# A change to a kernel

A Trainium2 kernel in raw Bass. Each change is traced through the code before it is run; then its result is given, and at the end why.

## The inputs

The reference program's inputs, by name, type and shape:

~~~text
x: float32 [3125, 256]
src: int32 [50000]
dst: int32 [50000]
edge_weight: float32 [50000]
L0_gnn_fc_w: float32 [3, 256, 256]
L0_gnn_fc_b: float32 [3, 256]
L0_gnn_ch_w: float32 [3, 4, 64, 64]
L0_gnn_ch_b: float32 [3, 4, 64]
L0_gnn_mlp_w: float32 [256, 768]
L0_gnn_mlp_b: float32 [256]
L1_gnn_theta_w: float32 [256, 256]
L1_gnn_theta_b: float32 [256]
L1_gnn_phi_w: float32 [256, 256]
L1_gnn_phi_b: float32 [256]
L2_gnn_W: float32 [256, 256]
L2_gnn_a_left: float32 [8, 32]
L2_gnn_a_right: float32 [8, 32]
L3_gnn_thetas: float32 [3, 256, 256]
L3_gnn_phis: float32 [3, 256, 256]
L3_gnn_gammas: float32 [3, 256]
L3_gnn_betas: float32 [3, 256]
~~~

## The kernel

This version passes the check below. Parts that the changes do not touch are left out, as marked.

~~~python
import concourse.bass as bass
from concourse import mybir
from contextlib import ExitStack, contextmanager
F32 = mybir.dt.float32
BF16 = mybir.dt.bfloat16
F16 = mybir.dt.float16
I32 = mybir.dt.int32
ALU = mybir.AluOpType
ACT = mybir.ActivationFunctionType
AX = mybir.AxisListType
ds = bass.ds
P = 128
N = 3125
E = 50000
D = 256
NT = (N + P - 1) // P
NP = NT * P
LAST = N - (NT - 1) * P
GT = 4
NG = -(-E // (P * GT))
SETS = 6
DEEP = 2 * SETS
ET = NG * GT
# ... lines 24 to 27 left out
LOW = -1e38
HEADS = 8
TW = D + HEADS
RW = D + 2 * HEADS
OB = 4
BT = 2 * GT
NB = ET // BT
LO = 32
HI = -(-(N + 1) // LO)
LAYERS = 3
NODE_UNROLL = 5
EPS = 1e-5
OOB = 60000.0
class Count:
    def __init__(self, eng, sem):
        self.eng, self.sem, self.n, self.turn, self.per, self.at = eng, sem, 0, 0, 0, 0
    def inc(self, ins):
        self.n += 1
        ins.then_inc(self.sem, 1)
        return ins
# ... lines 48 to 51 left out
    def link(self, ins):
        self.inc(ins)
        self.wait()
# ... lines 55 to 62 left out
def pipelined(total, unroll, eng, *steps, flat=False, head=0):
    most = max(lead for _, lead in steps)
    turns = 0 if flat else (total - head - max(most, 3)) // unroll
    def straight(s):
        for fn, lead in steps:
            if 0 <= s + lead < total:
                fn(s + lead, (s + lead) % unroll, (s + lead) // unroll)
    for s in range(-most, head):
        straight(s)
    if turns:
        with eng.Fori(0, turns) as i:
            for j in range(unroll):
                for fn, lead in steps:
                    fn(i * unroll + (head + j + lead), (j + lead) % unroll, i + (head + j + lead) // unroll)
    for s in range(head + turns * unroll, total):
        straight(s)
class Gathered:
    def __init__(self, sem):
        self.sem, self.before = sem, 0
# ... lines 82 to 96 left out
        before, Stage.used = Stage.used, sorted(s.num for s in self.sems)
# ... lines 98 to 109 left out
def build(nc, a, out):
    top = ExitStack()
    Stage.used = []
    with top:
        gathered = [Gathered(top.enter_context(nc.semaphore(f"gathered_{k}"))) for k in range(DEEP)]
        tails = [Gathered(top.enter_context(nc.semaphore(f"tail_{k}"))) for k in range(GT)]
        def sb(name, shape, dt=F32):
            return top.enter_context(nc.sbuf_tensor(name, shape, dt))
        def dram(name, shape, dt=F32):
            return nc.dram_tensor(name, shape, dt).ap()
        def carve(base, *wanted):
            at, made = 0, []
# ... lines 122 to 136 left out
        X = sb("X", [P, NT, D])
        ARENA = sb("ARENA", [P, NT * 3 * RW])
        AGW_BASE = ARENA[:, 0:NT * RW]
        AGW = AGW_BASE.rearrange("p (t d) -> p t d", d=RW)
        AGG = AGW[:, :, 0:D]
# ... lines 142 to 147 left out
        G, = carve(GBASE, ((SETS * GT, TW), F32))
# ... lines 149 to 164 left out
        NST, LOWE = sb("NST", [P, ET]), sb("LOWE", [P, ET])
# ... lines 166 to 171 left out
        before = sb("before", [P, P])
        upto = sb("upto", [P, P])
        iota_b = sb("iota_b", [P, P], BF16)
        iota_h = sb("iota_h", [P, ET], F16)
        GW = sb("GW", [P, LAYERS, 2, D])
        GB = sb("GB", [P, LAYERS, D])
        TURNED = sb("TURNED", [P, (3 * LAYERS + 3) * 2 * D])
        MW, TH1, DF1, W2, TH3, DF3 = carve(TURNED, ((LAYERS, 2, D), F32), *[((2, D), F32)] * 3, *[((LAYERS, 2, D), F32)] * 2)
        WA = sb("WA", [P, 2, 2 * HEADS])
        CHB, MB = sb("CHB", [P, LAYERS, D]), sb("MB", [P, D])
        B1 = sb("B1", [P, D])
        GAMT, BETT = sb("GAMT", [P, 2 * LAYERS]), sb("BETT", [P, 2 * LAYERS])
        DSTF, WE = sb("DSTF", [P, ET]), sb("WE", [P, ET])
        SRCI, BYSRC = sb("SRCI", [P, ET], I32), sb("BYSRC", [P, ET], I32)
        pos = BYSRC[:, :].bitcast(F32)
        dkey_hi = pos
        norm_out, norm_in = sb("norm_out", [P, NT]), sb("norm_in", [P, NT])
# ... lines 189 to 193 left out
        T = dram("table", [NP, D])
# ... lines 195 to 200 left out
        PRC, PAC = (rows[0:EP, :].rearrange("(p c) d -> p c d", c=CHAIN) for rows in (PR, PA))
        count_src, start_src = sb("count_src", [HI, LO]), sb("start_src", [HI, LO])
        count_dst, start_dst, small = (v[0:HI] for v in carve(ROWSUMS, ((LO,), F32), ((LO,), F32), ((LO + 2,), F32)))
        pick, rows_of = sb("pick", [HI, NT]), sb("rows_of", [HI, 4])
        START, CNT, HAS, LASTE, T1, T2_, T3 = range(7)
        CHUNKS = [slice(k, k + NODE_UNROLL) for k in range(0, NT - NODE_UNROLL, NODE_UNROLL)] + [slice(NT - NODE_UNROLL, NT - 1), slice(NT - 1, NT)]
        def one_hot(eng, dst, key, t, n, width):
            return eng.tensor_tensor(dst, key[:, ds(t, n)].unsqueeze(2).broadcast_to([P, n, width]),
                                     iota_b[:, 0:width].unsqueeze(1).broadcast_to([P, n, width]), ALU.is_equal)
        def one_hot_pairs(eng, dst, key, t, n, width, iota2):
            shape = [P, n // 2, width, 2]
            return eng.tensor_tensor(dst, key[:, ds(t, n)].rearrange("p (a b) -> p a b", b=2).unsqueeze(2).broadcast_to(shape),
                                     iota2[:, 0:width, :].unsqueeze(1).broadcast_to(shape), ALU.is_equal)
# ... lines 214 to 216 left out
        def setup():
            whole, part = E // CHAIN, E % CHAIN
            zero, misc, iota2, dst_i, brow_f = carve(
                TURNED, ((4 * ET,), F32), ((2 * RW + 2,), F32), ((HI, 2), BF16), ((ET,), I32), ((P + 1,), F32))
            sent, low_sent = misc[0:1, 0:RW], misc[0:1, RW:RW + D]
            prev_i, prev_f = misc[:, 2 * RW:2 * RW + 1].bitcast(I32), misc[:, 2 * RW + 1:2 * RW + 2]
            pads = slice(P - 32, P)
            key_tmp, iota_i, fc, ch, fcb, fcb_wide, hot, added, XT, TMP, spread, iota_pi = carve(
                WORK, ((2, ET), I32), ((ET,), I32), ((LAYERS * 2, D), F32), ((LAYERS * 2, D), F32), ((LAYERS * 2,), F32),
                ((LAYERS * 2, P), F32), ((2 * HB * (HI + LO),), BF16), ((HB, LO), F32), ((NODE_UNROLL, D), F32),
                ((NODE_UNROLL, D), F32), ((P,), F32), ((1,), I32))
# ... lines 228 to 234 stand in the diff
                         "hot", "made", "held", "summed", "wide", "gw_made", "gw_moved", "chain",
                         "spread", "picked", "rooted", "masks", "xturned", "xt", "product", "scaled", "done", "stored", "row_stored")
                (zeroed, filled, prev_in, padded, blank, src_in, dst_in, w_in, gcn_in, x_in, rest_in, cast_dst,
                 hot_sem, made, held, summed, wide, gw_made, gw_moved, chain,
                 spread_sem, picked, rooted, masks, xturned, xt, product, scaled, done, stored, row_stored) = (st.sem(n) for n in names)
                cols = st.stack.enter_context(nc.psum_tensor("set_cols", [P, 3, 512], F32))
                wide_ps = st.stack.enter_context(nc.psum_tensor("set_wide", [P, 4, 512], F32))
                picked_ps = st.stack.enter_context(nc.psum_tensor("set_pick", [P, 512], F32))
                block = st.block()
                @block.gpsimd
                def _(eng):
                    eng.memset(ident[:, :], 0.0).then_inc(zeroed, 1)
                    eng.memset(ones[:, :], 1.0).then_inc(zeroed, 1)
                    eng.iota(iota_i[:, :], pattern=[[1, ET]], base=0, channel_multiplier=0).then_inc(zeroed, 1)
                    eng.iota(iota_pi, pattern=[[0, 1]], base=0, channel_multiplier=1).then_inc(zeroed, 1)
                    eng.memset(ch, 0.0).then_inc(blank, 1)
                    eng.memset(X[:, NT - 1, :], 0.0).then_inc(blank, 1)
# ... lines 252 to 258 left out
                    eng.memset(spread[0:HI, 0:4 * NT], 0.0).then_inc(zeroed, 1)
                    eng.wait_ge(zeroed, 5)
                    eng.affine_select(out=spread[0:HI, 0:4 * NT], in_=spread[0:HI, 0:4 * NT], compare_op=ALU.not_equal, fill=1.0,
# ... lines 262 to 264 left out
                    eng.memset(low_sent, LOW).then_inc(zeroed, 1)
                    eng.wait_ge(zeroed, 8)
                    eng.memset(sent[0:1, D + HEADS:RW], LOW).then_inc(zeroed, 1)
                    eng.memset(added[0:HI], 0.0).then_inc(summed, 1)
                    with eng.Fori(0, steps) as i:
# ... lines 270 to 273 left out
                def _(eng):
                    def edges(columns, flat, sem):
                        eng.dma_start(columns[0:whole, :], flat[0:whole * CHAIN].rearrange("(p t) -> p t", t=CHAIN)).then_inc(sem, 16)
                        eng.dma_start(columns[whole:whole + 1, 0:part], flat[whole * CHAIN:E].rearrange("(o t) -> o t", o=1)).then_inc(sem, 16)
                    eng.wait_ge(padded, 4)
                    edges(SRCI, a["src"], src_in)
                    edges(dst_i, a["dst"], dst_in)
                    edges(WE, a["edge_weight"], w_in)
                    with nc.allow_non_contiguous_dma("the edge in front of each chain, and a bias across the partitions"):
                        ends = a["dst"][0:whole * CHAIN].rearrange("(p t) -> p t", t=CHAIN)[:, CHAIN - 1:CHAIN]
# ... lines 284 to 298 stand in the diff
                               a["L0_gnn_ch_b"].rearrange("(o l) c d -> o (l c d)", o=1), LAYERS * D)
                    spread_row(MB[:, :], a["L0_gnn_mlp_b"].rearrange("(o d) -> o d", o=1), D)
                    spread_row(B1[:, :], a["L1_gnn_theta_b"].rearrange("(o d) -> o d", o=1), D)
                    with nc.allow_non_contiguous_dma("factors and shifts by feature down the partitions"):
                        eng.dma_start(GAMT[:, :], a["L3_gnn_gammas"].rearrange("l (k p) -> p (l k)", p=P)).then_inc(rest_in, 16)
                        eng.dma_start(BETT[:, :], a["L3_gnn_betas"].rearrange("l (k p) -> p (l k)", p=P)).then_inc(rest_in, 16)
                    eng.wait_ge(zeroed, 9)
                    eng.dma_start(flag_src.rearrange("(p c) o -> p (c o)", p=P), zero[:, 0:ET]).then_inc(row_stored, 16)
                    for h in range(2):
                        eng.dma_start(ERE.rearrange("(p c) h -> p (c h)", p=P)[:, h * 4 * ET:(h + 1) * 4 * ET], zero).then_inc(row_stored, 16)
# ... lines 309 to 322 stand in the diff
                    def count(first, turns):
                        with eng.Fori(0, turns) as i:
                            for b in range(2):
                                n = i * 2 + (first + b)
                                eng.wait_ge(held, n + 1)
                                eng.wait_ge(hot_sem, n * 2 + 2)
                                for k in range(HB):
# ... lines 330 to 339 stand in the diff
                            for k in range(2):
                                last = eng.matmul(wide_ps[:, 2, m * D:m * D + D], fc[:, 2 * l + k, m * P:m * P + P],
                                                  ch[:, 2 * l + k, :], start=k == 0, stop=k == 1)
                        last.then_inc(gw_made, 1)
                        if l:
                            eng.wait_ge(gw_moved, 2 * l)
                        for k in range(2):
# ... lines 347 to 355 stand in the diff
                            eng.wait_ge(filled, 1)
                        if t >= 3:
                            eng.wait_ge(xt, t - 2)
                        for k in range(2):
                            last = eng.transpose(cols[:, t % 3, k * P:(k + 1) * P], X[:, t, k * P:(k + 1) * P], ident[:, :])
                        last.then_inc(xturned, 1)
                    def multiply(t, slot, _):
# ... lines 363 to 376 stand in the diff
                    eng.memset(SRCI[pads, part:ET], N).then_inc(padded, 1)
                    eng.memset(dst_i[pads, part:ET], N).then_inc(padded, 1)
                    eng.memset(WE[pads, part:ET], 0.0).then_inc(padded, 1)
                    eng.memset(prev_i, -1).then_inc(padded, 1)
                    eng.wait_ge(zeroed, 4)
                    c.inc(eng.tensor_copy(iota_p[:, :], iota_pi))
# ... lines 383 to 385 left out
                    eng.wait_ge(padded, 4)
# ... lines 387 to 390 left out
                        c.link(eng.tensor_copy(lo[:, :], key_tmp[:, 1]))
                    split(SRCI[:, :], key_hi, key_lo)
                    def hots(first, turns):
                        with eng.Fori(0, turns) as i:
                            for b in range(2):
                                n = i * 2 + (first + b)
# ... lines 397 to 407 stand in the diff
                    c.link(eng.tensor_reduce(rows_of[:, :], grid.rearrange("p t q -> p q t"), AX.X, ALU.add))
                    eng.wait_ge(summed, steps + 1)
                    c.link(eng.tensor_reduce(count_src[:, :], added[0:HI].rearrange("p t l -> p l t"), AX.X, ALU.add))
                    c.link(spread_counts(c, count_src, spread[0:HI, :].rearrange("p (q l) -> p q l", q=4)))
                    eng.sem_inc(spread_sem, 1)
# ... lines 413 to 424 stand in the diff
                    def finish(t, slot, _):
                        eng.wait_ge(scaled, t + 1)
                        eng.scalar_tensor_tensor(AGG[:, t, :], GB[:, 0, :], norm_out[:, t:t + 1], TMP[:, slot, :],
                                                 ALU.mult, ALU.add).then_inc(done, 1)
                    pipelined(NT, u, eng, (finish, 0), flat=True)
# ... lines 430 to 432 left out
                    c.link(eng.tensor_copy(brow_f, iota_i[:, 0:P + 1]))
                    c.link(eng.tensor_scalar(BROW[:, :], brow_f, float(CHAIN), float(CHAIN), ALU.mult, ALU.add))
                    c.inc(eng.tensor_scalar(key_tmp[:, 1], dst_i, LO - 1, None, ALU.bitwise_and))
                    c.link(eng.tensor_scalar(key_tmp[:, 0], dst_i, LO.bit_length() - 1, None, ALU.arith_shift_right))
                    c.inc(eng.tensor_copy(dkey_hi[:, :], key_tmp[:, 0]))
# ... lines 438 to 446 stand in the diff
                            for b in range(2):
                                n = i * 2 + (first + b)
# ... lines 449 to 468 stand in the diff
                            eng.wait_ge(rooted, 3)
# ... lines 470 to 476 stand in the diff
            c.link(c.eng.tensor_copy(chain, tmp_i))
            c.link(c.eng.scalar_tensor_tensor(place, chain, -float(CHAIN), edge, ALU.mult, ALU.add))
            c.link(c.eng.tensor_scalar(tmp, place, float(CHAIN), None, ALU.is_ge))
            c.link(c.eng.tensor_tensor(chain, chain, tmp, ALU.add))
            c.link(c.eng.scalar_tensor_tensor(place, tmp, -float(CHAIN), place, ALU.mult, ALU.add))
# ... lines 482 to 484 left out
        def node_numbers(c, w):
# ... lines 486 to 505 left out
            c.link(c.eng.tensor_scalar(ALONE[:, w, :], f[:, T1, :], -1.0, -LOW, ALU.add, ALU.mult))
# ... lines 507 to 510 left out
        def numbers_and_weights_beside(st, name):
            names = ("dhot", "dmade", "raw_in", "ph3_in", "ready", "wmade", "wmoved", "chain", "summed", "above", "spread",
                     "picked", "rooted", "over", "reached")
            (dhot, dmade, raw_in, ph3_in, ready, wmade, wmoved, chain, summed, above, spread_sem,
             picked, rooted, over, reached) = (st.sem(f"side_{n}") for n in names)
            hd = st.stack.enter_context(nc.psum_tensor(f"{name}_hd", [P, 512], F32))
            wp = st.stack.enter_context(nc.psum_tensor(f"{name}_wp", [P, 512], F32))
            dhi, dlo, spread, mlp, th1, ph1, w2, B1b, AV, th3 = carve(
                AGW_BASE, ((2, DB, HI), BF16), ((2, DB, LO), BF16), ((2, P), F32), ((2, LAYERS * D), F32),
                ((2, D), F32), ((2, D), F32), ((2, D), F32), ((D,), F32), ((2, D), F32), ((2 * LAYERS, D), F32))
            ph3 = mlp.rearrange("p m (l i) -> p (m l) i", l=LAYERS)
# ... lines 522 to 527 left out
            steps = NT // u
            def chain_step(g):
                return next(((n, w, g - g0) for n, (g0, w) in enumerate(((38, 1), (groups + 7, 0))) if 0 <= g - g0 <= steps + 2), None)
            groups = ET // DB
            TURN = 8
            turns = [(lambda m, k, l=l: mlp[:, m, l * D + k * P:l * D + k * P + P], MW[:, l]) for l in range(LAYERS)]
# ... lines 534 to 536 left out
            turns += [(lambda m, k, l=l: th3[:, 2 * l + m, k * P:k * P + P], TH3[:, l]) for l in range(LAYERS)]
# ... lines 538 to 541 left out
            def on_sync(eng):
                def loads(g, q, turn):
# ... lines 544 to 554 left out
                    if g == TURN + 8:
                        eng.wait_ge(wmoved, LAYERS)
                        eng.dma_start(ph3, a["L3_gnn_phis"].rearrange("l (m p) i -> p (l m) i", p=P)).then_inc(ph3_in, 16)
                return [], [(loads, 0)]
            def on_vector(eng):
# ... lines 560 to 564 left out
                def spread_both(n, count, start):
# ... lines 566 to 570 left out
                    eng.sem_inc(spread_sem, 1)
                def numbers(n, w):
                    eng.wait_ge(picked, n)
                    c.link(eng.tensor_copy(node_f[:, START:CNT + 1, :], wp[:, 0:2 * NT].rearrange("p (k t) -> p k t", k=2)))
                    node_numbers(c, w)
                def chains(n, w, i):
                    done = n * (steps + 1)
                    if i < steps:
                        if i == 0:
                            eng.wait_ge(wmoved, len(turns))
                        if done + i:
                            eng.wait_ge(over, done + i)
# ... lines 583 to 587 left out
                    if i == steps:
                        eng.wait_ge(over, done + steps)
# ... lines 590 to 600 left out
                    if i == steps + 2:
                        eng.wait_ge(over, done + steps + 1)
# ... lines 603 to 605 left out
                def extras(g, q, turn):
# ... lines 607 to 643 left out
                    if g == groups + 6:
                        numbers(2, 0)
                        eng.sem_inc(rooted, 1)
                    if g == groups + 8:
                        eng.wait_ge(rooted, 2)
# ... lines 649 to 655 left out
            def on_tensor(eng):
                def extras(g, q, turn):
# ... lines 658 to 667 left out
                    if g in (35, groups + 4):
                        eng.wait_ge(spread_sem, 1 if g == 35 else 2)
                        for k in range(2):
                            last = eng.matmul(wp[:, k * NT:(k + 1) * NT], spread[0:HI, k, :], pick[:, :], start=True, stop=True)
                        last.then_inc(picked, 1)
                    if chain_step(g) is not None:
                        n, w, i = chain_step(g)
                        done = n * (steps + 1)
                        if i < steps:
                            eng.wait_ge(reached, done + i + 1)
                            for j in range(u):
                                t = i * u + j
                                rows = slice(0, P if t < NT - 1 else HI * LO - (NT - 1) * P)
                                last = eng.matmul(kp[:, 0:2 * (P + 1)], onesb[rows, :], overs[rows, j, :], start=t == 0, stop=t == NT - 1)
                            last.then_inc(over, 1)
                        if i == steps + 1:
                            eng.wait_ge(reached, done + steps + 1)
# ... lines 685 to 687 left out
                    if j is not None:
                        nat = turns[j][0]
                        eng.wait_ge(raw_in, 8 * 16)
                        eng.wait_ge(ready, 2 if j >= len(turns) - LAYERS else 1)
# ... lines 692 to 698 left out
            def on_scalar(eng):
                def extras(g, q, turn):
                    j = turn_of(g - 1)
                    if j is not None:
                        eng.wait_ge(wmade, j + 1)
                        eng.activation(turns[j][1], wp[:, :].rearrange("p (k d) -> p k d", k=2), ACT.Copy).then_inc(wmoved, 1)
                    if g == groups + 7:
                        eng.wait_ge(rooted, 1)
                        eng.activation(norm_in[:, :], norm_in[:, :], ACT.Sqrt).then_inc(rooted, 1)
                return [], [(extras, 0)]
            return dict(flat=True, vector=on_vector, tensor=on_tensor, scalar=on_scalar, sync=on_sync)
        RANKS = ET // RB // 2
        def rank_beside(layer):
            first = (layer - 1) * RANKS
            steps = RANKS
            def beside(st, name):
# ... lines 715 to 720 left out
                def at(phase, fn):
# ... lines 722 to 725 left out
                def on_vector(eng):
# ... lines 727 to 731 left out
                    def places(k, b):
                        eng.wait_ge(met, k + 3)
                        for n in range(RB):
                            eng.scalar_tensor_tensor(rank_tmp[:, n, :], pb[:, n * P:(n + 1) * P], 2.0, upto[:, :],
                                                     ALU.is_equal, ALU.mult, accum_out=rank[:, 0, n:n + 1]).then_inc(passed, 1)
# ... lines 737 to 739 left out
                        eng.tensor_reduce(rank[:, 1, :], sel[:, :, :], AX.X, ALU.add).then_inc(passed, 1)
# ... lines 741 to 763 left out
                def on_scalar(eng):
                    eng.sem_inc(taken, 1)
                    def take(k, b):
                        eng.wait_ge(flipped, k + 1)
                        eng.wait_ge(met, k + 1)
                        eng.activation(rank_t[0:HI, b, 0, :], turned_hot[0:HI, 0, :], ACT.Copy)
                        eng.activation(rank_t[0:LO, b, 1, :], turned_hot[0:LO, 1, :], ACT.Copy)
                        eng.activation(rank_tf[0:HI, b, :], turned_hot[0:HI, 0, :], ACT.Copy).then_inc(taken, 1)
# ... lines 772 to 841 left out
        def node_products(name, stage, w1, out1, w2=None, out2=None, gather=None, table=None, table2=None, scatter=None, marks=None,
# ... lines 843 to 845 left out
            with Stage(nc, name) as st:
                names = ("staged", "turned", "xt", "made", "moved", "done", "chain", "passed", "stored", "selected", "crossed", "mended",
                         "ends_turned", "carried")
                staged, turned, xt, made, moved, done, chain, passed, stored, selected, crossed, mended, ends_turned, carried = (st.sem(n) for n in names)
                got = gathered[0:NT // u]
                if norm is not None:
                    added, aggregated, rooted, factors, apart = (
                        st.sem(n) for n in ("added", "aggregated", "rooted", "factors", "apart"))
# ... lines 854 to 859 left out
                if gather is not None or scatter is not None or marks is not None:
                    @block.gpsimd
                    def _(eng):
                        if gather is not None:
                            rows, index = gather
# ... lines 865 to 870 left out
                        if scatter is not None:
                            source, rows, index = scatter
                            for t in range(NT):
                                eng.wait_ge(done, u + t + 1)
# ... lines 875 to 879 left out
                def _(eng):
                    eng.sem_inc(done, u)
                    def select(t, slot, _):
                        eng.wait_ge(crossed, t + 1)
                        eng.tensor_scalar(SEL[:, slot, :], iota_b[:, :], KJ[:, crossing, ds(t, 1)], None, ALU.is_equal).then_inc(selected, 1)
# ... lines 885 to 890 left out
                    def add_up(t, slot, turn):
# ... lines 892 to 904 left out
                        eng.bn_stats(BS[:, slot, :], tile_of(X, t)).then_inc(added, 1)
# ... lines 906 to 911 left out
                    def apply(t, slot, _):
                        eng.wait_ge(rooted, t + 1)
# ... lines 914 to 919 left out
                    def ahead(t, slot, turn):
                        if gather is not None:
                            got[slot].arrived(eng, turn + 1)
                            eng.wait_ge(crossed, t + (u + 1))
                            eng.tensor_tensor(tile_of(AGG, t), xps[:, t % 2, 0:D], tile_of(AGG, t), ALU.add).then_inc(mended, 1)
# ... lines 925 to 938 left out
                def _(eng):
# ... lines 940 to 961 left out
                    def product(t, slot, _):
                        eng.wait_ge(xt, t + (u + 1))
                        eng.wait_ge(done, t + 2)
# ... lines 965 to 976 left out
                def _(eng):
                    eng.sem_inc(xt, u)
                    if crossing:
                        eng.wait_ge(ends_turned, 2)
                        eng.activation(CARRY, mps[:, 1, 0:D], ACT.Copy).then_inc(carried, 1)
                    def ahead(t, slot, _):
                        eng.wait_ge(turned, t + (u + 1))
                        eng.wait_ge(made_free, t + 1)
                        eng.activation(C[:, t, 0:D] if keep_turned else XT[:, slot, :], tps[:, t % 2, 0:D], ACT.Copy).then_inc(xt, 1)
                    def behind(t, slot, _):
                        eng.wait_ge(made, t + 1)
                        eng.wait_ge(done, t + 1)
                        eng.sem_inc(passed, 1)
                        out1(eng, t, slot, mps[:, t % 4, 0:D]).then_inc(done if out2 is None else moved, 1)
                    made_free = done
                    def square_root(t, slot, _):
                        eng.wait_ge(aggregated, t * 2 + 2)
                        eng.activation(root[:, slot:slot + 1], root[:, slot:slot + 1], ACT.Sqrt).then_inc(rooted, 1)
                    def keep(t, slot, _):
                        eng.wait_ge(factors, t * 2 + 2)
                        eng.activation(tile_of(X, t), tile_of(X, t), ACT.Identity,
                                       bias=shift[:, slot:slot + 1], scale=factor[:, slot:slot + 1]).then_inc(staged, 1)
# ... lines 999 to 1003 left out
                if tables:
                    @block.sync
                    def _(eng):
                        for at in CHUNKS:
                            eng.wait_ge(done, u + at.stop)
                            for src, dst in tables:
                                eng.dma_start(dst[at.start * P:at.stop * P, :].rearrange("(t p) d -> p t d", p=P),
                                              src[:, at, :]).then_inc(stored, 16)
                        eng.wait_ge(stored, len(CHUNKS) * 16 * len(tables))
# ... lines 1013 to 1026 left out
        def gcn_table(layer):
            def out1(eng, t, slot, ps):
                return eng.activation(TMP[:, slot, :], ps, ACT.Copy, scale=norm_out[:, ds(t, 1)])
            def out2(eng, t, slot, ps, done):
                eng.tensor_tensor(tile_of(X, t), ps[:, D:2 * D], tile_of(X, t), ALU.add)
                eng.scalar_tensor_tensor(tile_of(AGG, t), GB[:, layer, :], norm_out[:, ds(t, 1)], TMP[:, slot, :],
                                         ALU.mult, ALU.add).then_inc(done, 1)
# ... lines 1034 to 1036 left out
        def edge_pass(name, index, ops, mask, weighted, beside=nothing_beside, picks=()):
# ... lines 1038 to 1041 left out
            def slot(g, k):
                at = g % sets * GT + k
# ... lines 1044 to 1046 left out
            CH, BITS = 5, NT // 5
# ... lines 1048 to 1050 left out
            with Stage(nc, name) as st:
                got = gathered[0:sets]
                stored = [st.sem(f"stored{b}") for b in range(OB // 2)]
# ... lines 1054 to 1056 left out
                if picks:
                    keyed, laid, spread, hots, used = (st.sem(n) for n in ("keyed", "laid", "spread", "hots", "used"))
# ... lines 1059 to 1061 left out
                flat = side.get("flat", True)
# ... lines 1063 to 1066 left out
                def _(eng):
                    def store(g, q, turn):
                        if g == NG - 2:
                            eng.wait_ge(linked, g * GT + (GT + 8))
                            eng.dma_start(PRC[:, g * GT:(g + 1) * GT, :], O[:, g % OB, :, :]).then_inc(stored[g % OB // 2], 16)
                        elif g == NG - 1:
                            for k in range(GT):
                                eng.wait_ge(linked, g * GT + (k + 9))
                                eng.dma_start(PRC[:, g * GT + k:g * GT + k + 1, :], O[:, g % OB, k:k + 1, :]).then_inc(stored[g % OB // 2], 16)
# ... lines 1076 to 1097 left out
                def _(eng):
# ... lines 1099 to 1104 left out
                    def pick(g, q, turn):
# ... lines 1106 to 1120 left out
                    steps = [*early, *([(pick, 0)] if picks else []), *late]
# ... lines 1122 to 1126 left out
                def _(eng):
                    def move(g, q, turn):
                        if g < NG - 1:
                            got[g % sets].arrived(eng, dmas(g))
                        for h in range(2):
                            eng.wait_ge(linked, g * GT + (2 * h + 2))
                            bank = mv[:, 2 * (q % 2) + h, :]
                            for k in range(2):
                                if g == NG - 1:
                                    tails[2 * h + k].arrived(eng, 1)
                                last = eng.activation(bank[:, k * D:(k + 1) * D], slot(g, 2 * h + k), ACT.Copy,
                                                      scale=WE[:, ds(g * GT + (2 * h + k), 1)])
                            last.then_inc(moved, 1)
                    early, late = beside_on("scalar", eng)
                    steps = [*early, *([(move, 0)] if weighted else []), *late]
# ... lines 1142 to 1144 left out
                def _(eng):
                    eng.sem_inc(linked, 8)
                    def link(g, q, turn):
                        for k in range(GT):
                            if k == 0 and g >= OB and g % 2 == 0:
                                eng.wait_ge(stored[g % OB // 2], g // OB * 16)
                            if not weighted:
                                if g == NG - 1:
                                    tails[k].arrived(eng, 1)
                                elif k == 0:
                                    got[g % sets].arrived(eng, dmas(g))
                                here = slot(g, k)
                                if k == GT - 1 and g in pick_of:
                                    eng.wait_ge(used, (pick_of[g] + 1) * BITS)
                                    here = made_ps[:, pick_of[g] % 4, 0:D]
                            else:
                                if k % 2 == 0:
                                    eng.wait_ge(moved, g * 2 + (k // 2 + 1))
                                here = mv[:, 2 * (q % 2) + k // 2, k % 2 * D:(k % 2 + 1) * D]
                            if k == 0 and isinstance(g, int) and g == 0:
                                eng.tensor_copy(O[:, 0, 0, :], here).then_inc(linked, 1)
                                continue
                            eng.wait_ge(linked, g * GT + (k + 8))
                            behind = O[:, q % OB, k - 1, :] if k else O[:, (q - 1) % OB, GT - 1, :]
                            eng.scalar_tensor_tensor(O[:, q % OB, k, :], behind, mask[:, ds(g * GT + k, 1)], here, op0, op1).then_inc(linked, 1)
# ... lines 1170 to 1175 left out
                    def one_hots(g, q, turn):
                        if g in pick_of:
                            i = pick_of[g]
                            eng.wait_ge(spread, i + 1)
                            for c in range(BITS):
                                if i >= 2:
                                    eng.wait_ge(used, (i - 2) * BITS + c + 1)
                                at = slice(c * CH, (c + 1) * CH)
# ... lines 1184 to 1200 left out
        def batch_norm(name, layer, gather, w1=None, table=None, out_rows=None):
            u = NODE_UNROLL
            SELS, CARRY, HALVES = carve(GBASE, ((u, P), F32), ((D,), F32), ((2, P), F32))
            with Stage(nc, name) as st:
# ... lines 1205 to 1213 left out
                def _(eng):
                    rows, index = gather
# ... lines 1216 to 1220 left out
                def _(eng):
# ... lines 1222 to 1230 left out
                    def turn(t):
# ... lines 1232 to 1235 left out
                        for k in range(2):
                            at = slice(k * P, (k + 1) * P)
# ... lines 1238 to 1257 left out
                def _(eng):
# ... lines 1259 to 1270 left out
                    if w1 is None:
                        for c in range(NT // u):
                            at = slice(c * u, (c + 1) * u)
# ... lines 1274 to 1279 left out
                def _(eng):
# ... lines 1281 to 1320 left out
                    def rows_of(k):
# ... lines 1322 to 1331 left out
                        at = slice(k * u, (k + 1) * u)
                        c.link(eng.tensor_scalar(RST[:, at], MV[:, at, 1], EPS, None, ALU.add))
                        eng.sem_inc(spread, 1)
                    def factors_of(k):
                        at = slice(k * u, (k + 1) * u)
# ... lines 1337 to 1346 left out
                def _(eng):
                    for k in range(NT // u):
# ... lines 1349 to 1354 left out
                        rows = slice(k * u, min((k + 1) * u, NT - 1))
# ... lines 1356 to 1362 left out
        def all_beside(*parts):
            def beside(st, name):
                sides = [part(st, name) for part in parts]
                def steps_on(engine):
                    def steps(eng):
# ... lines 1368 to 1419 left out
        def attention_pass():
# ... lines 1421 to 1430 left out
            with Stage(nc, "att") as st:
                got = gathered[0:SETS]
                stored = [st.sem(f"stored{b}") for b in range(OB)]
# ... lines 1434 to 1466 left out
                def _(eng):
                    def pack(b, q, turn):
# ... lines 1469 to 1478 left out
                        rows = G[:, 2 * q % SETS * GT:2 * q % SETS * GT + BT, D:TW]
# ... lines 1480 to 1497 left out
                def _(eng):
# ... lines 1499 to 1542 left out
                    def gather_up(b, q, turn):
# ... lines 1544 to 1557 left out
                        for h in range(2):
                            if h == 0 and not at_start:
                                eng.wait_ge(linked, b * BT)
                            for k in range(2):
                                s = (2 * q + h) % SETS * GT + 2 * k
                                rows = G[:, s:s + 2, 0:D].rearrange("p t (h c) -> p t h c", h=HEADS)
# ... lines 1564 to 1594 left out
        def attention_nodes(w1, table):
            u = NODE_UNROLL
            ONE = 4 * u
            with Stage(nc, "comb") as st:
# ... lines 1599 to 1715 left out
                def _(eng):
# ... lines 1717 to 1737 left out
                    def scores(k):
                        T = chunk(k)
# ... lines 1740 to 1750 left out
                    def shares(k):
                        T = chunk(k)
# ... lines 1753 to 1763 left out
                    def join(k):
                        T = chunk(k)
# ... lines 1766 to 1777 left out
                    def factors_of(k):
                        T = chunk(k)
# ... lines 1780 to 1859 left out
~~~

## The check

Each version is built for the chip and then run in the instruction-level simulator with its race detector on. The run must end, and the outputs must be finite and agree with the reference within bounds. A version can fail by a data race, a semaphore race, a deadlock, NaN or inf, wrong values, a read of memory that it has not written, or a refusal by the build. The simulator fills memory that was never written with NaN and refuses most reads of bytes that still belong to an earlier tile.

## Change 1, to the kernel above

~~~diff
--- before.py
+++ after.py
@@ -228,7 +228,7 @@
             oh_hi = hot[:, 0:2 * HB * HI].rearrange("p (s a w b) -> p s a w b", s=2, b=2, w=HI)
             oh_lo = hot[:, 2 * HB * HI:2 * HB * (HI + LO)].rearrange("p (s a w b) -> p s a w b", s=2, b=2, w=LO)
             steps = ET // HB
-            half = steps // 2
+            MOST = 10
             u = NODE_UNROLL
             with Stage(nc, "set") as st:
                 names = ("zeroed", "filled", "prev_in", "padded", "blank", "src_in", "dst_in", "w_in", "gcn_in", "x_in", "rest_in", "cast_dst",
@@ -284,15 +284,15 @@
                         eng.dma_start(prev_i[1:P, :], ends).then_inc(prev_in, 16)
                         eng.wait_ge(blank, 2)
                         eng.dma_start(fcb, a["L0_gnn_fc_b"].rearrange("l (k p) -> p (l k)", p=P)).then_inc(gcn_in, 16)
+                    for k in range(NT // u):
+                        rows = slice(k * u, min((k + 1) * u, NT - 1))
+                        eng.dma_start(X[:, rows, :], a["x"][rows.start * P:rows.stop * P, :].rearrange("(t p) d -> p t d", p=P)).then_inc(x_in, 16)
+                    eng.dma_start(X[0:LAST, NT - 1, :], a["x"][(NT - 1) * P:N, :]).then_inc(x_in, 16)
                     eng.dma_start(fc, a["L0_gnn_fc_w"].rearrange("l (k p) i -> p (l k) i", p=P)).then_inc(gcn_in, 16)
                     for c in range(4):
                         for l in range(LAYERS):
                             eng.dma_start(ch[64 * (c % 2):64 * (c % 2) + 64, 2 * l + c // 2, 64 * c:64 * c + 64],
                                           a["L0_gnn_ch_w"][l, c]).then_inc(gcn_in, 16)
-                    for k in range(NT // u):
-                        rows = slice(k * u, min((k + 1) * u, NT - 1))
-                        eng.dma_start(X[:, rows, :], a["x"][rows.start * P:rows.stop * P, :].rearrange("(t p) d -> p t d", p=P)).then_inc(x_in, 16)
-                    eng.dma_start(X[0:LAST, NT - 1, :], a["x"][(NT - 1) * P:N, :]).then_inc(x_in, 16)
                     def spread_row(dst, src, width):
                         eng.dma_start(dst, src.broadcast_to([P, width])).then_inc(rest_in, 16)
                     spread_row(CHB[:, :, :].rearrange("p l d -> p (l d)"),
@@ -309,14 +309,14 @@
                     eng.dma_start(PR[ROW_ZERO:ROW_ZERO + 1, :], zero[0:1, 0:D]).then_inc(row_stored, 16)
                     eng.dma_start(PR[ROW_LOW:ROW_LOW + 1, :], low_sent).then_inc(row_stored, 16)
                     eng.dma_start(PA[ROW_ZERO:ROW_ZERO + 1, :], sent).then_inc(row_stored, 16)
-                    for k in range(NT // u):
-                        eng.wait_ge(done, (k + 1) * u)
-                        eng.dma_start(T[k * u * P:(k + 1) * u * P, :].rearrange("(t p) d -> p t d", p=P),
-                                      AGG[:, k * u:(k + 1) * u, :]).then_inc(stored, 16)
+                    for at in CHUNKS:
+                        eng.wait_ge(done, at.stop)
+                        eng.dma_start(T[at.start * P:at.stop * P, :].rearrange("(t p) d -> p t d", p=P),
+                                      AGG[:, at, :]).then_inc(stored, 16)
                     eng.wait_ge(rest_in, 80)
                     eng.wait_ge(w_in, 32)
                     eng.wait_ge(row_stored, 96)
-                    eng.wait_ge(stored, NT // u * 16)
+                    eng.wait_ge(stored, len(CHUNKS) * 16)
                 @block.tensor
                 def _(eng):
                     eng.sem_inc(made, 2)
@@ -330,10 +330,7 @@
                                     last = eng.matmul(wide_ps[0:HI, b, k * LO:(k + 1) * LO], oh_hi[:, b, k // 2, :, k % 2],
                                                       oh_lo[:, b, k // 2, :, k % 2], start=True, stop=True)
                                 last.then_inc(made, 1)
-                    count(0, half // 2)
-                    eng.wait_ge(gcn_in, 14 * 16)
-                    eng.wait_ge(wide, 2 * LAYERS)
-                    for l in range(LAYERS):
+                    def layer_weights(l):
                         if l:
                             eng.wait_ge(gw_moved, 2 * l - 1)
                         for m in range(2):
@@ -347,9 +344,14 @@
                             last = eng.matmul(wide_ps[:, 3, 0:D], fcb_wide[:, 2 * l + k, :], ch[:, 2 * l + k, :],
                                               start=k == 0, stop=k == 1)
                         last.then_inc(gw_made, 1)
-                    count(half // 2 * 2, (steps - half // 2 * 2) // 2)
-                    eng.wait_ge(spread_sem, 1)
-                    eng.matmul(picked_ps[:, 0:NT], spread[0:HI, :], pick[:, :], start=True, stop=True).then_inc(picked, 1)
+                    count(0, MOST)
+                    eng.wait_ge(gcn_in, 14 * 16)
+                    eng.wait_ge(wide, 2 * LAYERS)
+                    layer_weights(0)
+                    count(2 * MOST, steps // 2 - MOST)
+                    def pick_counts():
+                        eng.wait_ge(spread_sem, 1)
+                        eng.matmul(picked_ps[:, 0:NT], spread[0:HI, :], pick[:, :], start=True, stop=True).then_inc(picked, 1)
                     def turn(t, slot, _):
                         if t == 0:
                             eng.wait_ge(x_in, 16 * (NT // u + 1))
@@ -363,14 +365,19 @@
                         eng.wait_ge(xt, t + 1)
                         if t < 4:
                             eng.wait_ge(held, steps + 2)
-                            eng.wait_ge(gw_moved, 2 * LAYERS)
+                            eng.wait_ge(gw_moved, 2)
                         else:
+                            if t == 4:
+                                pick_counts()
                             eng.wait_ge(scaled, t - 3)
                         for k in range(2):
                             last = eng.matmul(wide_ps[:, t % 4, 0:D], XT[:, slot, k * P:(k + 1) * P], GW[:, 0, k, :],
                                               start=k == 0, stop=k == 1)
                         last.then_inc(product, 1)
                     pipelined(NT, u, eng, (turn, 2), (multiply, 0), flat=True)
+                    eng.wait_ge(scaled, NT)
+                    for l in range(1, LAYERS):
+                        layer_weights(l)
                 @block.vector
                 def _(eng):
                     c = Count(eng, chain)
@@ -397,11 +404,17 @@
                                 eng.wait_ge(made, n + 1)
                                 one_hot_pairs(eng, oh_hi[:, b], key_hi, n * HB, HB, HI, iota2).then_inc(hot_sem, 1)
                                 one_hot_pairs(eng, oh_lo[:, b], key_lo, n * HB, HB, LO, iota2).then_inc(hot_sem, 1)
-                    hots(0, half // 2)
+                    hots(0, MOST)
                     eng.wait_ge(gcn_in, 14 * 16)
                     for q in range(2 * LAYERS):
                         eng.tensor_scalar(fcb_wide[:, q, :], ones[:, :], fcb[:, q:q + 1], None, ALU.mult).then_inc(wide, 1)
-                    hots(half // 2 * 2, (steps - half // 2 * 2) // 2)
+                    hots(2 * MOST, steps // 2 - MOST)
+                    eng.wait_ge(cast_dst, 1)
+                    eng.wait_ge(prev_in, 16)
+                    c.link(eng.tensor_copy(prev_f, prev_i))
+                    c.inc(eng.tensor_tensor(NST[:, 1:ET], DSTF[:, 1:ET], DSTF[:, 0:ET - 1], ALU.is_equal))
+                    c.link(eng.tensor_tensor(NST[:, 0:1], DSTF[:, 0:1], prev_f, ALU.is_equal))
+                    c.link(eng.tensor_scalar(LOWE[:, :], NST[:, :], -1.0, -LOW, ALU.add, ALU.mult))
                     eng.wait_ge(filled, 4)
                     grid = spread[0:HI, 0:4 * NT].rearrange("p (t q) -> p t q", q=4)
                     c.inc(eng.tensor_reduce(pick[:, :], grid, AX.X, ALU.add))
@@ -413,12 +426,6 @@
                     eng.wait_ge(picked, 1)
                     c.link(eng.tensor_scalar(norm_out[:, :], picked_ps[:, 0:NT], 1.0, None, ALU.max))
                     eng.sem_inc(rooted, 1)
-                    eng.wait_ge(cast_dst, 1)
-                    eng.wait_ge(prev_in, 16)
-                    c.link(eng.tensor_copy(prev_f, prev_i))
-                    c.inc(eng.tensor_tensor(NST[:, 1:ET], DSTF[:, 1:ET], DSTF[:, 0:ET - 1], ALU.is_equal))
-                    c.link(eng.tensor_tensor(NST[:, 0:1], DSTF[:, 0:1], prev_f, ALU.is_equal))
-                    c.link(eng.tensor_scalar(LOWE[:, :], NST[:, :], -1.0, -LOW, ALU.add, ALU.mult))
                     eng.wait_ge(rooted, 2)
                     c.link(eng.reciprocal(norm_out[:, :], norm_out[:, :]))
                     eng.sem_inc(rooted, 1)
@@ -438,9 +445,6 @@
                     c.link(eng.tensor_copy(dkey_lo[:, :], key_tmp[:, 1]))
                 @block.scalar
                 def _(eng):
-                    eng.wait_ge(dst_in, 32)
-                    eng.wait_ge(padded, 4)
-                    eng.activation(DSTF[:, :], dst_i, ACT.Copy).then_inc(cast_dst, 1)
                     eng.sem_inc(held, 2)
                     def hold(first, turns):
                         with eng.Fori(0, turns) as i:
@@ -449,20 +453,26 @@
                                 eng.wait_ge(made, n + 3)
                                 eng.activation(HIST[0:HI, ds(n * HB, HB), :],
                                                wide_ps[0:HI, b, 0:HB * LO].rearrange("p (k l) -> p k l", l=LO), ACT.Copy).then_inc(held, 1)
-                    hold(0, half // 2)
-                    for l in range(LAYERS):
+                    def move_weights(l):
                         eng.wait_ge(gw_made, 2 * l + 1)
                         eng.activation(GW[:, l], wide_ps[:, 2, :].rearrange("p (k d) -> p k d", k=2), ACT.Copy).then_inc(gw_moved, 1)
                         eng.wait_ge(gw_made, 2 * l + 2)
                         eng.activation(GB[:, l, :], wide_ps[:, 3, 0:D], ACT.Copy).then_inc(gw_moved, 1)
-                    hold(half // 2 * 2, (steps - half // 2 * 2) // 2)
-                    eng.wait_ge(rooted, 1)
-                    eng.activation(norm_out[:, :], norm_out[:, :], ACT.Sqrt).then_inc(rooted, 1)
+                    hold(0, MOST)
+                    move_weights(0)
+                    eng.wait_ge(dst_in, 32)
+                    eng.wait_ge(padded, 4)
+                    eng.activation(DSTF[:, :], dst_i, ACT.Copy).then_inc(cast_dst, 1)
+                    hold(2 * MOST, steps // 2 - MOST)
                     def take(t, slot, _):
                         eng.wait_ge(xturned, t + 1)
                         if t >= u:
                             eng.wait_ge(product, t - u + 1)
                         eng.activation(XT[:, slot, :], cols[:, t % 3, 0:D], ACT.Copy).then_inc(xt, 1)
+                    for t in range(4):
+                        take(t, t, 0)
+                    eng.wait_ge(rooted, 1)
+                    eng.activation(norm_out[:, :], norm_out[:, :], ACT.Sqrt).then_inc(rooted, 1)
                     def scale(t, slot, _):
                         eng.wait_ge(product, t + 1)
                         if t == 0:
@@ -470,7 +480,12 @@
                         if t >= u:
                             eng.wait_ge(done, t - u + 1)
                         eng.activation(TMP[:, slot, :], wide_ps[:, t % 4, 0:D], ACT.Copy, scale=norm_out[:, t:t + 1]).then_inc(scaled, 1)
-                    pipelined(NT, u, eng, (take, 1), (scale, 0), flat=True)
+                    for t in range(NT):
+                        scale(t, t % u, t // u)
+                        if t + 4 < NT:
+                            take(t + 4, (t + 4) % u, (t + 4) // u)
+                    for l in range(1, LAYERS):
+                        move_weights(l)
         def whole_chains(c, edge, chain, place, tmp, tmp_i):
             c.link(c.eng.tensor_scalar(chain, edge, 1.0 / CHAIN, None, ALU.mult))
             c.link(c.eng.tensor_copy(tmp_i, chain))
~~~

### Trace

1. The diff, hunk by hunk.
   - `half` is replaced by `MOST = 10`.
   - Sync: the X loads (`x_in`) move ahead of the `fc`/`ch` loads (`gcn_in`).
   - Sync: the stores of T go by `CHUNKS`, and the `stored` total changes.
   - Tensor: the layer weight products become `layer_weights(l)` (wide_ps banks 2 and 3, `gw_made`). Layer 0 sits between the counts, layers 1 and 2 at the end.
   - Tensor: the matmul into `picked_ps` becomes `pick_counts()`, called in `multiply` at t == 4. The `gw_moved` wait becomes 2.
   - Vector: `hots` is split at `MOST`, and the NST/LOWE block moves ahead of the spread and `picked`.
   - Scalar: the DSTF cast, `move_weights`, takes and square root are reordered. `pipelined((take, 1), (scale, 0))` becomes explicit loops with four takes in front.

2. `MOST`. `count(0, MOST)` covers n = 0..19, then `count(2 * MOST, steps // 2 - MOST)` covers the rest; `hots` and `hold` use the same numbers, so the three engines agree. HB is not printed, so `steps` is not known here. With ET = 392 and HB * LO within a 512-column bank, HB is at most 12 or 16 by shape. For an HB of 14, steps = 28 and the second call runs 4 turns, n = 20..27. The split covers each n once wherever `steps` is even and above 20.

3. Sync loads. `gcn_in` gets 1 from `fcb`, 1 from `fc` and 12 from `ch`, which is 14, as `wait_ge(gcn_in, 14 * 16)` expects. X has NT // u = 5 chunk loads plus one, 6 in all, matching `16 * (NT // u + 1)`. The last X load needs the gpsimd memset of X[:, 24, :], and `eng.wait_ge(blank, 2)` still precedes it. Moving the loads keeps that order.

4. Sync stores. NT = 25 and u = 5, so `CHUNKS` is slices 0:5, 5:10, 10:15, 15:20, 20:24 and 24:25, six in all. Each waits `done` at its `stop`, up to 25; rows up to 25 * 128 = NP fit T. The total of 6 * 16 matches six DMAs. Each chunk is written by `finish` before its store, so this closes.

5. Banks in the early part. `count` uses wide_ps banks 0 and 1, and `layer_weights(0)` uses 2 and 3. `multiply` for t < 4 waits `held` at steps + 2 (initial 2 plus every hold) and `gw_moved` at 2, so banks 0..3 have all been read by then. For t >= 4 the bank t % 4 was last read by scale(t - 4), and `wait_ge(scaled, t - 3)` covers it. The Trainium skill, on PSUM, says two engines on the same bank and quadrant at once raise an error; these waits keep the two apart. Layers 1 and 2 come after `wait_ge(scaled, NT)`, so banks 2 and 3 are drained there.

6. Vector's moved block. It waits `cast_dst` 1 and `prev_in` 16. Scalar now raises `cast_dst` after `hold(0, MOST)` and `move_weights(0)`, which need only vector's first `hots` and `wide` plus tensor's first count and layer 0. Vector has issued those before this point. For its second `hots` vector needs `made`, which tensor gives as `held` rises; scalar's second `hold` comes after the cast, whose waits are on DMAs and pads. No cycle arises here.

7. The pick chain across engines. Question: can `picked` be reached in the new order? Vector runs `eng.sem_inc(spread_sem, 1)`, then `eng.wait_ge(picked, 1)`, then writes norm_out and does `eng.sem_inc(rooted, 1)`. After that it waits `rooted` 2, takes the reciprocal and raises `rooted` to 3. Scalar's order is takes 0..3, then `eng.wait_ge(rooted, 1)`, the square root raising `rooted` to 2, then `scale(0)`, which waits `product` 1 and `rooted` 3. Only after `scale(0)` does `take(4, ...)` run.

8. Tensor, by hand, with `pipelined(NT, u, eng, (turn, 2), (multiply, 0), flat=True)`. s = -2 runs turn(0) and s = -1 turn(1).
   - s = 0: turn(2), multiply(0), which needs xt 1 from take(0).
   - s = 1: turn(3) waits xt 1, then multiply(1) waits xt 2.
   - s = 2: turn(4) waits xt 2, then multiply(2) waits xt 3.
   - s = 3: turn(5) waits xt 3, then multiply(3) waits xt 4.
   - s = 4: turn(6) waits xt 4, which the four takes give. Then multiply(4) starts.

   The four takes need xturned 1..4 and no product, since `if t >= u` is false for them, so everything up to turn(6) can finish.

9. multiply(4). Its first line is `eng.wait_ge(xt, t + 1)`, that is xt >= 5, ahead of `if t < 4:` and of the branch with `pick_counts()`. The setup scalar block is printed whole across diff and kernel: `xt` there is raised only by `take`, and the start increment is `eng.sem_inc(held, 2)`, not on `xt`. So `xt` stands at 4 until take(4).

10. Does anything else free take(4)? It follows `scale(0, ...)` in scalar's program order, and scalar stands even earlier, at `wait_ge(rooted, 1)`. `rooted` 1 comes from vector after `picked` 1, and the only increment of `picked` is in `pick_counts()`, behind the wait for xt >= 5. The ring is: tensor waits for take(4), scalar waits for `rooted` 1, vector waits for `picked`, tensor. The Trainium skill's architecture page says each engine has its own instruction stream and they meet only through semaphores, so no engine steps past its blocked wait. No printed line on gpsimd or sync raises `xt`, `picked` or `rooted`. In the removed order the matmul into `picked_ps` stood before the whole pipeline, ahead of every `xt` wait.

11. Remaining places. The tail `layer_weights(1)` and `(2)` with `move_weights` pair up: `gw_made` reaches 6 and `gw_moved` 2l - 1 and 2l are met in order. In the scalar loop, take(t + 4) for t + 4 >= 5 waits product t, which scale(t) already exceeds. TMP slot reuse keeps its `done` wait. These would be sound if reached.

12. Weighing. No race, unwritten read or illegal operand shows in the printed changes. The ring of step 10 is entered on every schedule, since it follows from program order alone: xt stops at 4 and tensor needs 5. The setup stage is expected never to finish, with tensor, vector, scalar and then sync (waiting on `done`) all standing. The forecast is a deadlock.

Verdict before the run: it deadlocks (chance of passing: 3 in 100).

### Result

The version deadlocked.

~~~text
DeadlockException: Deadlock detected!
simulate(): machine quiescent with 7 timeline(s) still parked — deadlock:
  Core 0: DVE waits for PE, PE waits for ACT, ACT waits for DVE.
  The program has branches, so an instruction said to be still to come may never run.
  Core 0: DVE is stuck at I-617 (TensorScalarPtr, kernel.py:427): set_picked (Sem137) is 0 and must be >= 1. PE I-321 (Matmult, kernel.py:354) would add 1, but comes 1 instruction after I-320, where PE is stuck.
  Core 0: PE is stuck at I-320 (EventSemaphore, just before kernel.py:354): set_xt (Sem141) is 4 and must be >= 5. ACT I-791 (Activation, kernel.py:471) would add 1, but comes 3 instructions after I-786, where ACT is stuck; 20 more instructions would add to it.
  Core 0: ACT is stuck at I-786 (Activation, kernel.py:475): set_rooted (Sem138) is 0 and must be >= 1. DVE I-619 (EventSemaphore, just before kernel.py:430) would add 1, but comes 1 instruction after I-617, where DVE is stuck; 2 more instructions would add to it.
  Core 0: SP is stuck at I-145 (DMACopy, kernel.py:314): set_done (Sem144) is 0 and must be >= 5. DVE I-625 (TensorScalarPtr, kernel.py:434) would add 1, but comes 4 instructions after I-617, where DVE is stuck; 24 more instructions would add to it.
  Core 0: PL is stuck at I-942 (EventSemaphore, just before kernel.py:105): barrier_Pool_Activation_PE_DVE_SP_gather (Sem96) is 0 and must be >= 4. ACT I-933 (Drain, just after kernel.py:460) would add 1, but comes 93 instructions after I-786, where ACT is stuck; 71 more instructions would add to it.
~~~

## Trying a fix

Steps 9 and 10 found this ring. PE I-320 is the wait with `set_xt` at 4 against 5, DVE I-617 has `set_picked` at 0 against 1, and ACT I-786 has `set_rooted` at 0 against 1. SP, at `set_done` 0, only follows.

~~~diff
--- before.py
+++ after.py
@@ -363,4 +363,6 @@
                         last.then_inc(xturned, 1)
                     def multiply(t, slot, _):
+                        if t == 4:
+                            pick_counts()
                         eng.wait_ge(xt, t + 1)
                         if t < 4:
@@ -368,6 +370,4 @@
                             eng.wait_ge(gw_moved, 2)
                         else:
-                            if t == 4:
-                                pick_counts()
                             eng.wait_ge(scaled, t - 3)
                         for k in range(2):
~~~

Before `pick_counts()` tensor now needs only `xt` 4, which the four early takes give, and `spread_sem`, which vector raises without `picked`. Then `rooted` reaches 3, `scale(0)` runs and `take(4)` lifts `xt` to 5. `picked_ps` is a PSUM tensor of its own, so no bank is newly shared. A race in the left-out lines, hidden until now by the deadlock, remains the main risk. Chance of passing: 88 in 100.

The patched version passed the check.

The run confirms that the setup stage ends and that no race hidden by the deadlock turned up in the simulator; the patched version was not run on a chip. The patch cures the ring and gives up no part of the change. The forecast's "needs only `xt` 4" and `spread_sem` is too narrow: the products before it also wait for `x_in`, `filled`, `held` and `gw_moved`, none of which needs `picked`. Calling `pick_counts()` right after the products of t == 3 would break the ring as well; it would then also stand ahead of turn(6).

## Why change 1 failed

The deciding rule comes from the code's program order, with the Trainium skill's architecture page: engines have their own instruction streams and synchronize only through semaphores. An increment that stands behind a wait cannot help to satisfy that wait.

On a chip. A chip would hang too, by that rule; not run.

The trace in hindsight. The forecast was right, and by the real cause. Steps 8 to 10 decided it, and they hold.

Step 2 left `steps` open, because HB is not printed; "For an HB of 14, steps = 28" is only its example, and it did not bear on the verdict. Its bound "at most 12 or 16" is loose: 512 columns over `LO = 32` give 16, and nothing printed gives 12.

The result settles that the early part of the stage runs through, since PE, ACT and DVE all reached the ring. The patched version, which differs from the failing one only in the place of `pick_counts()`, settles the doubts over the store chunks, the moved NST block and the late layer weights together, as far as the simulator's check goes.

To carry over. When a semaphore-raising instruction is moved into a later step of its engine's pipeline, list every wait that now stands in front of it in program order, and check that none needs an increment which comes, through whatever chain of engines, only after that semaphore is raised.
